# First hand-synchronised kernel for two masked graph-attention layers with residual and layer norm, spread over all five engines

A Trainium2 kernel in raw Bass, reviewed for correctness before it was run.

## The reference

~~~python
import numpy as np
import jax
import jax.numpy as jnp
def _softmax(x, axis=-1):
    return jax.nn.softmax(x, axis=axis)
def _gelu(x):
    return jax.nn.gelu(x, approximate=True)
def _silu(x):
    return jax.nn.silu(x)
def _sigmoid(x):
    return jax.nn.sigmoid(x)
def _layernorm(x, axis=-1, eps=1e-05):
    m = jnp.mean(x, axis=axis, keepdims=True)
    v = jnp.var(x, axis=axis, keepdims=True)
    return (x - m) / jnp.sqrt(v + eps)
def _scatter_add(tgt, idx, src, axis=0):
    return tgt.at[idx].add(src)
def _segment_sum(src, seg, n):
    return jax.ops.segment_sum(src, seg, n)
kernel_name = 'mk_adj_resnorm_d2_adj_r2_43e054'
def setup_inputs(seed: int=0):
    np.random.seed(seed)
    _w = jnp.asarray
    def _rec_inputs():
        import jax
        import jax.numpy as jnp
        _gk = jax.random.key(seed)
        x = -9.806e-05 + 1 * jax.random.normal(jax.random.fold_in(_gk, 1), (4096, 64), jnp.float32)
        _w = (1.0 + jnp.arange(4096, dtype=jnp.float32)) ** (-0.5)
        _w = _w / _w.mean()
        _pij = jnp.clip(0.00195312 * _w[:, None] * _w[None, :], 0.0, 1.0)
        _a = jax.random.uniform(jax.random.fold_in(_gk, 2), (4096, 4096)) < _pij
        adj = _a.astype(jnp.int32)
        return (x, adj)
    x, adj = _rec_inputs()
    def _L0_gnn_setup():
        import jax, jax.numpy as jnp
        import numpy as np
        ALPHA = 0.2
        NEG_BIG = -9000000000000000.0
        key = jax.random.key(seed)
        k1, k2, k3, k4, k5 = jax.random.split(key, 5)
        N, M, F_in, F_out = (4096, 4096, 64, 64)
        item_embs = jax.random.normal(k1, (N, F_in), dtype=jnp.float32)
        entity_embs = jax.random.normal(k2, (M, F_in), dtype=jnp.float32)
        adj = jax.random.randint(k3, (N, M), 0, 2, dtype=jnp.int32)
        W = jax.random.normal(k4, (F_in, F_out), dtype=jnp.float32)
        a = jax.random.normal(k5, (2 * F_out, 1), dtype=jnp.float32)
        return {'item_embs': item_embs, 'entity_embs': entity_embs, 'adj': adj, 'W': W, 'a': a}
    _L0_gnn_all = _L0_gnn_setup()
    _L0_gnn_in = {k: v for k, v in _L0_gnn_all.items() if k in ('entity_embs', 'W', 'a')}
    del _L0_gnn_all
    def _L1_gnn_setup():
        import jax, jax.numpy as jnp
        import numpy as np
        N = 4096
        F_IN = 64
        F_OUT = 64
        ALPHA = 0.2
        NEG_INF = -9000000000000000.0
        key = jax.random.key(seed)
        k1, k2, k3, k4 = jax.random.split(key, 4)
        h = jax.random.normal(k1, (N, F_IN), dtype=jnp.float32)
        adj = jax.random.randint(k2, (N, N), 0, 2, dtype=jnp.int32)
        W = jax.random.normal(k3, (F_OUT, F_IN), dtype=jnp.float32) * (1.0 / np.sqrt(F_IN))
        a = jax.random.normal(k4, (2 * F_OUT,), dtype=jnp.float32) * (1.0 / np.sqrt(2 * F_OUT))
        return {'h': h, 'adj': adj, 'W': W, 'a': a}
    _L1_gnn_all = _L1_gnn_setup()
    _L1_gnn_in = {k: v for k, v in _L1_gnn_all.items() if k in ('W', 'a')}
    del _L1_gnn_all
    return {'x': x, 'adj': adj, 'L0_gnn_entity_embs': _L0_gnn_in['entity_embs'], 'L0_gnn_W': _L0_gnn_in['W'], 'L0_gnn_a': _L0_gnn_in['a'], 'L1_gnn_W': _L1_gnn_in['W'], 'L1_gnn_a': _L1_gnn_in['a']}
def reference(x, adj, L0_gnn_entity_embs, L0_gnn_W, L0_gnn_a, L1_gnn_W, L1_gnn_a):
    import jax
    import jax.numpy as jnp
    def _L0_gnn_ref(item_embs, entity_embs, adj, W, a):
        import jax, jax.numpy as jnp
        import numpy as np
        ALPHA = 0.2
        NEG_BIG = -9000000000000000.0
        F_out = W.shape[1]
        Wh = item_embs @ W
        We = entity_embs @ W
        a1 = a[:F_out, 0]
        a2 = a[F_out:, 0]
        scores = (Wh @ a1)[:, None] + (We @ a2)[None, :]
        e = jnp.where(scores > 0, scores, ALPHA * scores)
        e = jnp.where(adj > 0, e, NEG_BIG)
        attention = jax.nn.softmax(e, axis=1)
        entity_emb_weighted = attention @ entity_embs
        h_prime = entity_emb_weighted + item_embs
        return jax.nn.elu(h_prime)
    def _L1_gnn_ref(h, adj, W, a):
        import jax, jax.numpy as jnp
        import numpy as np
        N = 4096
        F_IN = 64
        F_OUT = 64
        ALPHA = 0.2
        NEG_INF = -9000000000000000.0
        Wh = h @ W.T
        a1, a2 = (a[:F_OUT], a[F_OUT:])
        src = Wh @ a1
        dst = Wh @ a2
        e = jax.nn.leaky_relu(src[:, None] + dst[None, :], negative_slope=ALPHA)
        scores = jnp.where(adj > 0, e, NEG_INF)
        attention = jax.nn.softmax(scores, axis=1)
        h_prime = attention @ Wh
        return jax.nn.elu(h_prime)
    x = _layernorm(x + _L0_gnn_ref(x, L0_gnn_entity_embs, adj, L0_gnn_W, L0_gnn_a), axis=-1)
    x = _layernorm(x + _L1_gnn_ref(x, adj, L1_gnn_W, L1_gnn_a), axis=-1)
    return x
_drawn_inputs = setup_inputs
def setup_inputs(seed=0):
    import zlib
    import numpy as np
    out = dict(_drawn_inputs(seed))
    spreads = {}
    factors = {}
    for name, (base, spread) in spreads.items():
        noise = np.random.default_rng([zlib.crc32(name.encode()), seed]).standard_normal(out[name].shape)
        drawn = base * np.exp(spread * noise) if base else spread * noise
        out[name] = jnp.asarray(drawn.astype(out[name].dtype))
    for name, factor in factors.items():
        out[name] = (out[name] * factor).astype(out[name].dtype)
    return out
~~~

## The kernel

A first version; none has passed the check yet.

The kernel runs two graph-attention layers over 4096 nodes. Scores are laid out with neighbours on partitions and 1024 rows (eight row tiles) on the free axis. The edge mask and a per-row softmax offset are added in PSUM by TensorE, VectorE applies leaky ReLU as `max(0.8s, -0.8d)`, ScalarE takes the exponential with `d` as bias, and TensorE multiplies by the values with an extra ones column for the denominator. While one group of rows is scored, the next group's adjacency is loaded, masked and reduced to a row maximum. The previous group's normalisation, ELU and layer norm run on GpSimd at the same time.

~~~python
from contextlib import ExitStack
import concourse.bass as bass
from concourse import mybir
ALU = mybir.AluOpType
ACT = mybir.ActivationFunctionType
AX = mybir.AxisListType
F32 = mybir.dt.float32
BF16 = mybir.dt.bfloat16
I32 = mybir.dt.int32
U8 = mybir.dt.uint8
P = 128
SLOPE = 0.2
EPS = 1e-5
SHRINK = 2.0 ** -40
BIG = 2.0 ** 60
def two_attention_layers(nc, x, adj, e, eT, xT, w0T, a0, w1, w1T, a1, out):
    N, F = x.shape
    T = N // P
    GT = 8
    G = T // GT
    GW = GT * P
    H = N // 2
    BANK = 512
    VW = F + 1
    SIX = 6
    LEAD = GT // 2 * SIX
    with ExitStack() as ctx:
        def sb(name, shape, dt):
            return ctx.enter_context(nc.sbuf_tensor(name, shape, dt))
        def sem(name):
            return ctx.enter_context(nc.semaphore(name))
        absent = sb("absent", [P, 2 * GT, N], BF16)
        edges = sb("edges", [P, 2, H], I32)
        d_row = sb("d_row", [P, N], F32)
        s_row = sb("s_row", [P, 2, GW], F32)
        probs = sb("probs", [P, 2, GW], F32)
        nodes = sb("nodes", [P, T, F], F32)
        values = sb("values", [P, T, VW], F32)
        unused = sb("unused", [P, H], U8)
        u_rows = sb("u_rows", [P, GW], BF16)
        attended = sb("attended", [P, GT, VW], F32)
        tmp_a = sb("tmp_a", [P, GT, F], F32)
        tmp_b = sb("tmp_b", [P, GT, F], F32)
        ident = sb("ident", [P, P], F32)
        ident_b = sb("ident_b", [P, P], BF16)
        minus_big = sb("minus_big", [P, P], BF16)
        ones = sb("ones", [P, P], F32)
        ones_b = sb("ones_b", [P, P], BF16)
        value_sum = sb("value_sum", [P, VW], F32)
        d_col = sb("d_col", [P, T], F32)
        nd8_col = sb("nd8_col", [P, T], F32)
        s_col = sb("s_col", [P, T], F32)
        s8_col = sb("s8_col", [P, T], F32)
        s2_col = sb("s2_col", [P, T], F32)
        low = sb("low", [P, 2, GT], F32)
        lowest = sb("lowest", [P, GT], F32)
        empty = sb("empty", [P, 2, GT], F32)
        mz = sb("mz", [P, 6, GT], F32)
        u_parts = sb("u_parts", [P, GT, 3], BF16)
        dens = sb("dens", [P, 2, GT], F32)
        stats = sb("stats", [P, 4, GT], F32)
        half_neg = sb("half_neg", [P, GT], F32)
        w0T_sb = sb("w0T_sb", [F, F], F32)
        w1_sb = sb("w1_sb", [F, F], F32)
        a_sb = sb("a_sb", [F, 2, 2], F32)
        a_rep = tmp_a[0:F, 0:4, :].rearrange("f (l h) c -> f l (h c)", l=2)
        w_rep = sb("w_rep", [F, 2, P], F32)
        w_src = sb("w_src", [F, 2], F32)
        into1 = sb("into1", [F, F + 2], F32)
        turned = probs[0:F, :, 0:BANK]
        work = [ctx.enter_context(nc.psum_tensor(f"work{i}", [P, GW], F32)) for i in range(2)]
        acc = ctx.enter_context(nc.psum_tensor("acc", [P, 2, BANK], F32))
        misc = ctx.enter_context(nc.psum_tensor("misc", [P, 2, BANK], F32))
        eT_sb = absent[0:F, GT:GT + 2, :].rearrange("p a b -> p (a b)").bitcast(F32)
        xT_sb = absent[0:F, GT + 2:GT + 4, :].rearrange("p a b -> p (a b)").bitcast(F32)
        weights_in = sem("weights_in")
        nodes_in = sem("nodes_in")
        columns_in = sem("columns_in")
        chunk_in = [sem("chunk_in0"), sem("chunk_in1")]
        chunk_masked = sem("chunk_masked")
        consts_made = sem("consts_made")
        ones_made = sem("ones_made")
        reps_made = sem("reps_made")
        weights_done = sem("weights_done")
        weights_kept = sem("weights_kept")
        turned_done = sem("turned_done")
        turned_kept = sem("turned_kept")
        node_done = sem("node_done")
        node_kept = sem("node_kept")
        sum_done = sem("sum_done")
        sum_kept = sem("sum_kept")
        cols_made = sem("cols_made")
        row_low = sem("row_low")
        lowest_made = sem("lowest_made")
        pool_step = sem("pool_step")
        parts_made = sem("parts_made")
        diag_made = sem("diag_made")
        spread_done = sem("spread_done")
        spread_kept = sem("spread_kept")
        rows_done = sem("rows_done")
        rows_kept = sem("rows_kept")
        filled = sem("filled")
        scored = sem("scored")
        exped = sem("exped")
        used = sem("used")
        acc_kept = sem("acc_kept")
        den_made = sem("den_made")
        neg_made = sem("neg_made")
        neg_exped = sem("neg_exped")
        y_made = sem("y_made")
        mean_made = sem("mean_made")
        square_made = sem("square_made")
        var_made = sem("var_made")
        normed = sem("normed")
        stored = sem("stored")
        block = ctx.enter_context(nc.Block())
        def by_tile(a):
            return a.rearrange("(t p) f -> p t f", p=P)
        @block.sync
        def _(sp):
            for to, frm in ((w0T_sb[:, :], w0T), (w1_sb[:, :], w1), (into1[:, 0:F], w1T),
                            (a_sb[:, 0, :], a0), (a_sb[:, 1, :], a1)):
                sp.dma_start(to, frm).then_inc(weights_in, 16)
            sp.dma_start(eT_sb, eT).then_inc(columns_in, 16)
            sp.dma_start(xT_sb, xT).then_inc(columns_in, 16)
            def load_tile(layer, t, first):
                for half in range(2):
                    if not first:
                        sp.wait_ge(chunk_masked, 2 * T * layer + 2 * t + half - 1)
                    sp.dma_start(edges[:, half, :],
                                 adj[bass.ds(t * P, P), half * H:(half + 1) * H]
                                 ).then_inc(chunk_in[half], 16)
            load_tile(0, 0, True)
            sp.dma_start(nodes[:, :, :], by_tile(x)).then_inc(nodes_in, 16)
            sp.dma_start(values[:, :, 0:F], by_tile(e)).then_inc(nodes_in, 16)
            with sp.Fori(1, T) as t:
                load_tile(0, t, False)
            with sp.Fori(0, T) as t:
                load_tile(1, t, False)
            for g in range(G):
                sp.wait_ge(normed, G + g + 1)
                sp.dma_start(by_tile(out)[:, g * GT:(g + 1) * GT, :],
                             nodes[:, g * GT:(g + 1) * GT, :]).then_inc(stored, 16)
            sp.wait_ge(stored, 16 * G)
        @block.gpsimd
        def _(pool):
            steps = [0]
            def mine(ins):
                steps[0] += 1
                ins.then_inc(pool_step, 1)
                pool.wait_ge(pool_step, steps[0])
            mine(pool.memset(ident[:, :], 0.0))
            mine(pool.affine_select(out=ident[:, :], in_=ident[:, :], compare_op=ALU.not_equal,
                                    fill=1.0, base=0, pattern=[[-1, P]], channel_multiplier=1))
            mine(pool.tensor_copy(ident_b[:, :], ident[:, :]))
            mine(pool.tensor_scalar(minus_big[:, :], ident[:, :], -BIG, None, ALU.mult))
            pool.memset(half_neg[:, :], -0.5).then_inc(consts_made, 1)
            def columns(layer):
                pool.wait_ge(node_kept, 8 * (layer + 1))
                mine(pool.tensor_scalar(nd8_col[:, :], d_col[:, :], -(1 - SLOPE), None, ALU.mult))
                mine(pool.tensor_scalar(s8_col[:, :], s_col[:, :], 1 - SLOPE, None, ALU.mult))
                pool.tensor_scalar(s2_col[:, :], s_col[:, :], SLOPE, None,
                                   ALU.mult).then_inc(cols_made, 1)
                pool.wait_ge(cols_made, layer + 1)
            def diagonal(layer, g):
                n = layer * G + g
                if n >= 2:
                    pool.wait_ge(scored, T * (n - 1))
                pool.tensor_tensor(
                    s_row[:, n % 2, :].rearrange("p (k q) -> p k q", k=GT),
                    ident[:, :].unsqueeze(1).to_broadcast([P, GT, P]),
                    s8_col[:, g * GT:(g + 1) * GT].unsqueeze(2).to_broadcast([P, GT, P]),
                    ALU.mult).then_inc(diag_made, 1)
            def guard(layer, g):
                n = layer * G + g
                cols = slice(g * GT, (g + 1) * GT)
                pool.wait_ge(lowest_made, n + 1)
                mine(pool.tensor_scalar(empty[:, n % 2, :], lowest[:, :], 0.5, None, ALU.is_gt))
                mine(pool.tensor_scalar(mz[:, 0, :], lowest[:, :], -1.0 / SHRINK, None, ALU.mult))
                mine(pool.tensor_tensor(mz[:, 1, :], mz[:, 0, :], s_col[:, cols], ALU.add))
                mine(pool.tensor_scalar(mz[:, 2, :], mz[:, 1, :], 0.0, SLOPE, ALU.min, ALU.mult))
                mine(pool.tensor_scalar(mz[:, 3, :], mz[:, 1, :], 0.0, None, ALU.max))
                mine(pool.tensor_tensor(mz[:, 4, :], mz[:, 2, :], mz[:, 3, :], ALU.add))
                mine(pool.tensor_tensor(mz[:, 5, :], s2_col[:, cols], mz[:, 4, :], ALU.subtract))
                if n >= 1:
                    pool.wait_ge(rows_done, n)
                mine(pool.tensor_copy(u_parts[:, :, 0], mz[:, 5, :]))
                mine(pool.tensor_tensor(mz[:, 0, :], mz[:, 5, :], u_parts[:, :, 0], ALU.subtract))
                mine(pool.tensor_copy(u_parts[:, :, 1], mz[:, 0, :]))
                mine(pool.tensor_tensor(mz[:, 1, :], mz[:, 0, :], u_parts[:, :, 1], ALU.subtract))
                pool.tensor_copy(u_parts[:, :, 2], mz[:, 1, :]).then_inc(parts_made, 1)
                pool.wait_ge(parts_made, n + 1)
            def wide(column):
                return column.unsqueeze(2).to_broadcast([P, GT, F])
            def finish(layer, g):
                n = layer * G + g
                here = nodes[:, g * GT:(g + 1) * GT, :]
                pool.wait_ge(acc_kept, n + 1)
                if n == 0:
                    pool.wait_ge(nodes_in, 32)
                pool.wait_ge(sum_kept, layer + 1)
                mine(pool.tensor_tensor(
                    tmp_a[:, :, :], value_sum[:, 0:F].unsqueeze(1).to_broadcast([P, GT, F]),
                    wide(empty[:, n % 2, :]), ALU.mult))
                mine(pool.tensor_tensor(tmp_b[:, :, :], attended[:, :, 0:F], tmp_a[:, :, :], ALU.add))
                pool.wait_ge(den_made, 2 * (n + 1))
                mine(pool.tensor_tensor(tmp_a[:, :, :], tmp_b[:, :, :], wide(dens[:, 1, :]), ALU.mult))
                h, other = tmp_a, tmp_b
                if layer == 0:
                    mine(pool.tensor_tensor(tmp_b[:, :, :], tmp_a[:, :, :], here, ALU.add))
                    h, other = tmp_b, tmp_a
                pool.tensor_scalar(other[:, :, :], h[:, :, :], 0.0, None, ALU.min).then_inc(neg_made, 1)
                mine(pool.tensor_scalar(h[:, :, :], h[:, :, :], 0.0, -1.0, ALU.max, ALU.add))
                pool.wait_ge(neg_exped, n + 1)
                mine(pool.tensor_tensor(h[:, :, :], h[:, :, :], other[:, :, :], ALU.add))
                pool.tensor_tensor(here, here, h[:, :, :], ALU.add).then_inc(y_made, 1)
                pool.wait_ge(mean_made, n + 1)
                mine(pool.tensor_scalar(stats[:, 1, :], stats[:, 0, :], 1.0 / F, None, ALU.mult))
                mine(pool.tensor_tensor(here, here, wide(stats[:, 1, :]), ALU.subtract))
                pool.tensor_tensor(tmp_a[:, :, :], here, here, ALU.mult).then_inc(square_made, 1)
                pool.wait_ge(var_made, n + 1)
                mine(pool.tensor_scalar(stats[:, 3, :], stats[:, 2, :], 1.0 / F, EPS, ALU.mult, ALU.add))
                mine(pool.tensor_tensor(stats[:, 1, :], stats[:, 3, :], half_neg[:, :], ALU.pow))
                pool.tensor_tensor(here, here, wide(stats[:, 1, :]), ALU.mult).then_inc(normed, 1)
            for layer in range(2):
                columns(layer)
                diagonal(layer, 0)
                guard(layer, 0)
                for g in range(G):
                    if g + 1 < G:
                        diagonal(layer, g + 1)
                    if g > 0:
                        finish(layer, g - 1)
                    if g + 1 < G:
                        guard(layer, g + 1)
                finish(layer, G - 1)
        @block.scalar
        def _(act):
            def mask_chunk(layer, t, k, half):
                act.wait_ge(chunk_in[half], 16 * T * layer + 16 * (t + 1))
                nc.scalar.activation(absent[:, k, half * H:(half + 1) * H], edges[:, half, :],
                                     ACT.Relu, bias=1.0, scale=-1.0).then_inc(chunk_masked, 1)
            def exp_step(layer, g, jt, slot):
                act.wait_ge(scored, (layer * G + g) * T + jt + 1)
                nc.scalar.activation(probs[:, slot, :], probs[:, slot, :], ACT.Exp,
                                     bias=d_col[:, bass.ds(jt, 1)]).then_inc(exped, 1)
            def keep_node(layer):
                for c in range(T // 4):
                    tiles = slice(4 * c, 4 * c + 4)
                    act.wait_ge(node_done, 8 * layer + c + 1)
                    if layer == 0:
                        nc.scalar.copy(d_col[:, tiles], acc[:, c % 2, 0:4])
                        nc.scalar.copy(s_col[:, tiles], acc[:, c % 2, 4:8])
                    else:
                        got = acc[:, c % 2, 0:4 * (F + 2)].rearrange("p (t f) -> p t f", t=4)
                        nc.scalar.copy(values[:, tiles, 0:F], got[:, :, 0:F])
                        nc.scalar.copy(d_col[:, tiles], got[:, :, F])
                        nc.scalar.copy(s_col[:, tiles], got[:, :, F + 1])
                    nc.scalar.mul(d_row[:, c * BANK:(c + 1) * BANK], work[c % 2][:, 0:BANK],
                                  -SHRINK).then_inc(node_kept, 1)
            def keep_spread(n):
                act.wait_ge(spread_done, n + 1)
                nc.scalar.copy(s_row[:, n % 2, :], misc[:, :, :].rearrange("p a b -> p (a b)")
                               ).then_inc(spread_kept, 1)
            def keep_rows(n):
                act.wait_ge(rows_done, n + 1)
                at = 32 * (n % 2)
                nc.scalar.copy(u_rows[at:at + 3, :], misc[0:3, :, :].rearrange("p a b -> p (a b)")
                               ).then_inc(rows_kept, 1)
            def keep_sum(layer):
                act.wait_ge(sum_done, layer + 1)
                nc.scalar.copy(value_sum[:, :], misc[:, 0, 0:VW]).then_inc(sum_kept, 1)
            def keep_acc(n):
                act.wait_ge(used, T * (n + 1))
                nc.scalar.copy(attended[:, :, :].rearrange("p (a k) f -> p a (k f)", a=2),
                               acc[:, :, 0:4 * VW]).then_inc(acc_kept, 1)
            def exp_neg(layer, g):
                n = layer * G + g
                act.wait_ge(neg_made, n + 1)
                it = tmp_a if layer == 0 else tmp_b
                nc.scalar.activation(it[:, :, :], it[:, :, :], ACT.Exp).then_inc(neg_exped, 1)
            def group(layer, g):
                n = layer * G + g
                nxt = n + 1
                incoming = nxt < 2 * G
                nlayer, ng = nxt // G, nxt % G
                if incoming and nxt >= 2:
                    act.wait_ge(filled, T * (nxt - 1))
                def six(q, first):
                    for i in range(SIX):
                        exp_step(layer, g, q * SIX + i, i % 2)
                        if first and i == 0 and g > 0:
                            keep_acc(n - 1)
                        if incoming and i < 4:
                            k = q * 2 + i // 2
                            mask_chunk(nlayer, k + ng * GT, k + (nxt % 2) * GT, i % 2)
                six(0, True)
                with act.Fori(1, GT // 2) as q:
                    six(q, False)
                if g > 0:
                    exp_neg(layer, g - 1)
                if g + 1 < G:
                    keep_spread(n + 1)
                with act.Fori(LEAD // 2, T // 2) as q:
                    for i in range(2):
                        exp_step(layer, g, q * 2 + i, i)
                if g + 1 < G:
                    keep_rows(n + 1)
            keep_node(0)
            with act.Fori(0, GT) as k:
                for half in range(2):
                    mask_chunk(0, k, k, half)
            for layer in range(2):
                if layer == 1:
                    keep_node(1)
                keep_sum(layer)
                keep_spread(layer * G)
                keep_rows(layer * G)
                for g in range(G):
                    group(layer, g)
                keep_acc(layer * G + G - 1)
                exp_neg(layer, G - 1)
        @block.vector
        def _(dve):
            dve.memset(ones[:, :], 1.0).then_inc(ones_made, 1)
            dve.memset(ones_b[:, :], 1.0).then_inc(ones_made, 1)
            dve.wait_ge(ones_made, 2)
            dve.wait_ge(weights_in, 16 * 5)
            for layer in range(2):
                dve.tensor_scalar(a_rep[:, layer, :], ones[0:F, :], a_sb[:, layer, 1:2], None,
                                  ALU.mult).then_inc(reps_made, 1)
            dve.wait_ge(weights_done, 1)
            dve.tensor_copy(w_rep[:, 0, :], misc[0:F, 0, 0:P])
            dve.tensor_copy(w_rep[:, 1, :], misc[0:F, 0, P:2 * P])
            dve.tensor_copy(into1[:, F:F + 1], misc[0:F, 0, P:P + 1])
            dve.tensor_copy(into1[:, F + 1:F + 2], misc[0:F, 0, 2 * P + 1:2 * P + 2])
            dve.tensor_copy(w_src[:, 0:1], misc[0:F, 0, 2 * P:2 * P + 1]).then_inc(weights_kept, 1)
            dve.wait_ge(nodes_in, 32)
            dve.memset(values[:, :, F:F + 1], 1.0).then_inc(ones_made, 1)
            def lowest_of_chunk(layer, g, k, half):
                n = layer * G + g
                c = 2 * (n * GT + k) + half
                dve.wait_ge(chunk_masked, c + 1)
                if c > 0:
                    dve.wait_ge(row_low, c)
                dve.tensor_tensor_reduce(
                    out=unused[:, :], in0=absent[:, (n % 2) * GT + k, half * H:(half + 1) * H],
                    in1=d_row[:, half * H:(half + 1) * H], scale=1.0, scalar=BIG,
                    op0=ALU.add, op1=ALU.min,
                    accum_out=low[:, half, k:k + 1]).then_inc(row_low, 1)
            def lowest_of_group(layer, g):
                n = layer * G + g
                dve.wait_ge(row_low, 2 * GT * (n + 1))
                dve.tensor_tensor(lowest[:, :], low[:, 0, :], low[:, 1, :],
                                  ALU.min).then_inc(lowest_made, 1)
            def score_step(layer, g, jt):
                n = layer * G + g
                step = n * T + jt
                dve.wait_ge(filled, step + 1)
                if step >= 2:
                    dve.wait_ge(used, step - 1)
                dve.scalar_tensor_tensor(out=probs[:, jt % 2, :], in0=s_row[:, n % 2, :],
                                         scalar=nd8_col[:, jt:jt + 1], in1=work[jt % 2][:, :],
                                         op0=ALU.max, op1=ALU.add).then_inc(scored, 1)
            def denominator(layer, g):
                n = layer * G + g
                dve.wait_ge(acc_kept, n + 1)
                dve.scalar_tensor_tensor(out=dens[:, 0, :], in0=empty[:, n % 2, :], scalar=float(N),
                                         in1=attended[:, :, F], op0=ALU.mult,
                                         op1=ALU.add).then_inc(den_made, 1)
                dve.wait_ge(den_made, 2 * n + 1)
                dve.reciprocal(dens[:, 1, :], dens[:, 0, :]).then_inc(den_made, 1)
            def row_sums(layer, g, second):
                n = layer * G + g
                if not second:
                    dve.wait_ge(y_made, n + 1)
                    dve.tensor_reduce(stats[:, 0, :], nodes[:, g * GT:(g + 1) * GT, :], AX.X,
                                      ALU.add).then_inc(mean_made, 1)
                else:
                    dve.wait_ge(square_made, n + 1)
                    dve.tensor_reduce(stats[:, 2, :], tmp_a[:, :, :], AX.X,
                                      ALU.add).then_inc(var_made, 1)
            def turn_nodes():
                for c in range(T // 4):
                    dve.wait_ge(turned_done, c + 1)
                    dve.tensor_copy(turned[:, c % 2, :],
                                    misc[0:F, c % 2, :]).then_inc(turned_kept, 1)
            for layer in range(2):
                if layer == 1:
                    turn_nodes()
                dve.wait_ge(node_kept, 8 * (layer + 1))
                for k in range(GT):
                    for half in range(2):
                        lowest_of_chunk(layer, 0, k, half)
                lowest_of_group(layer, 0)
                dve.wait_ge(cols_made, layer + 1)
                for g in range(G):
                    dve.wait_ge(spread_kept, layer * G + g + 1)
                    for jt in range(T):
                        score_step(layer, g, jt)
                        if g > 0 and jt == 6:
                            denominator(layer, g - 1)
                        if g > 0 and jt == 27:
                            row_sums(layer, g - 1, False)
                        if g > 0 and jt == 30:
                            row_sums(layer, g - 1, True)
                        i = jt - 2
                        if g + 1 < G and 0 <= i < LEAD and i % 3 < 2:
                            lowest_of_chunk(layer, g + 1, i // 3, i % 3)
                        if g + 1 < G and i == LEAD:
                            lowest_of_group(layer, g + 1)
                denominator(layer, G - 1)
                row_sums(layer, G - 1, False)
                row_sums(layer, G - 1, True)
        @block.tensor
        def _(pe):
            pe.wait_ge(ones_made, 2)
            pe.wait_ge(weights_in, 16 * 5)
            pe.wait_ge(reps_made, 2)
            pe.matmul(misc[0:F, 0, 0:P], w0T_sb[:, :], a_rep[:, 0, :], start=True, stop=True)
            pe.matmul(misc[0:F, 0, P:2 * P], w1_sb[:, :], a_rep[:, 1, :], start=True, stop=True)
            pe.matmul(misc[0:F, 0, 2 * P:2 * P + 1], w0T_sb[:, :], a_sb[:, 0, 0:1],
                      start=True, stop=True)
            pe.matmul(misc[0:F, 0, 2 * P + 1:2 * P + 2], w1_sb[:, :], a_sb[:, 1, 0:1],
                      start=True, stop=True).then_inc(weights_done, 1)
            pe.wait_ge(weights_kept, 1)
            pe.wait_ge(columns_in, 32)
            def node0():
                for c in range(T // 4):
                    if c >= 2:
                        pe.wait_ge(node_kept, c - 1)
                    pe.matmul(work[c % 2][:, 0:BANK], w_rep[:, 0, :],
                              eT_sb[:, c * BANK:(c + 1) * BANK], start=True, stop=True)
                    for i in range(4):
                        t = 4 * c + i
                        pe.matmul(acc[:, c % 2, i:i + 1], eT_sb[:, t * P:(t + 1) * P],
                                  w_rep[:, 0, 0:1], start=True, stop=True)
                        last = pe.matmul(acc[:, c % 2, 4 + i:5 + i], xT_sb[:, t * P:(t + 1) * P],
                                         w_src[:, 0:1], start=True, stop=True)
                    last.then_inc(node_done, 1)
            def node1():
                pe.wait_ge(consts_made, 1)
                pe.wait_ge(acc_kept, G)
                for c in range(T // 4):
                    pe.wait_ge(normed, c // 2 + 1)
                    if c >= 2:
                        pe.wait_ge(turned_kept, c - 1)
                    for i in range(4):
                        last = pe.transpose(misc[0:F, c % 2, i * P:(i + 1) * P],
                                            nodes[:, 4 * c + i, :], ident[:, :])
                    last.then_inc(turned_done, 1)
                    pe.wait_ge(turned_kept, c + 1)
                    if c >= 2:
                        pe.wait_ge(node_kept, 8 + c - 1)
                    pe.matmul(work[c % 2][:, 0:BANK], w_rep[:, 1, :], turned[:, c % 2, :],
                              start=True, stop=True)
                    for i in range(4):
                        last = pe.matmul(acc[:, c % 2, i * (F + 2):(i + 1) * (F + 2)],
                                         turned[:, c % 2, i * P:(i + 1) * P], into1[:, :],
                                         start=True, stop=True)
                    last.then_inc(node_done, 1)
            def sum_values(layer):
                pe.wait_ge(node_kept, 8 * (layer + 1))
                pe.wait_ge(ones_made, 3)
                for t in range(T):
                    last = pe.matmul(misc[:, 0, 0:VW], ones[:, :], values[:, t, :],
                                     start=(t == 0), stop=(t == T - 1))
                last.then_inc(sum_done, 1)
                pe.wait_ge(sum_kept, layer + 1)
            def spread(n):
                pe.wait_ge(diag_made, n + 1)
                if n % G > 0:
                    pe.wait_ge(rows_kept, n)
                for b in range(2):
                    last = pe.matmul(misc[:, b, :], ones[:, :],
                                     s_row[:, n % 2, b * BANK:(b + 1) * BANK],
                                     start=True, stop=True)
                last.then_inc(spread_done, 1)
            def rows(n):
                pe.wait_ge(parts_made, n + 1)
                pe.wait_ge(spread_kept, n + 1)
                for k in range(GT):
                    last = pe.matmul(misc[0:3, k // 4, (k % 4) * P:(k % 4 + 1) * P],
                                     u_parts[:, k, :], ident_b[:, :], start=True, stop=True)
                last.then_inc(rows_done, 1)
                pe.wait_ge(rows_kept, n + 1)
            def fill(n, jt, slot, fresh):
                if not fresh:
                    pe.wait_ge(scored, n * T + jt - 1)
                at = 32 * (n % 2)
                for b in range(2):
                    cols = slice(b * BANK, (b + 1) * BANK)
                    pe.matmul(work[slot][:, cols], ones_b[at:at + 3, :], u_rows[at:at + 3, cols],
                              start=True, stop=False)
                    for k in range(4 * b, 4 * b + 4):
                        last = pe.matmul(work[slot][:, k * P:(k + 1) * P],
                                         absent[:, (n % 2) * GT + k, bass.ds(jt * P, P)],
                                         minus_big[:, :], start=False, stop=(k % 4 == 3))
                last.then_inc(filled, 1)
            def use(n, jt, slot, first):
                pe.wait_ge(exped, n * T + jt + 1)
                for k in range(GT):
                    last = pe.matmul(acc[:, k // 4, (k % 4) * VW:(k % 4 + 1) * VW],
                                     probs[:, slot, k * P:(k + 1) * P],
                                     values[:, bass.ds(jt, 1), :].rearrange("p a f -> p (a f)"),
                                     start=(first and k % 4 == 0), stop=False,
                                     skip_group_check=True)
                last.then_inc(used, 1)
            node0()
            for layer in range(2):
                if layer == 1:
                    node1()
                sum_values(layer)
                spread(layer * G)
                rows(layer * G)
                for g in range(G):
                    n = layer * G + g
                    for jt in range(2):
                        fill(n, jt, jt, n == 0)
                        if g > 0:
                            use(n - 1, T - 2 + jt, jt, False)
                    if g > 0:
                        pe.wait_ge(acc_kept, n)
                    for jt in range(2, 4):
                        fill(n, jt, jt % 2, False)
                        use(n, jt - 2, jt % 2, jt == 2)
                    with pe.Fori(2, LEAD // 2) as q:
                        for i in range(2):
                            fill(n, q * 2 + i, i, False)
                            use(n, q * 2 + i - 2, i, False)
                    if g + 1 < G:
                        spread(n + 1)
                    with pe.Fori(LEAD // 2, T // 2) as q:
                        for i in range(2):
                            fill(n, q * 2 + i, i, False)
                            use(n, q * 2 + i - 2, i, False)
                    if g + 1 < G:
                        rows(n + 1)
                for jt in range(T - 2, T):
                    use(layer * G + G - 1, jt, jt % 2, False)
def kernel(x, adj, L0_gnn_entity_embs, L0_gnn_W, L0_gnn_a, L1_gnn_W, L1_gnn_a):
    import numpy as _np
    import concourse.bacc as _bacc
    from concourse import mybir as _mybir
    from concourse.bass_utils import run_bass_kernel_spmd as _run
    nc = _bacc.Bacc("TRN2", target_bir_lowering=False, num_devices=1)
    x, e = _np.asarray(x), _np.asarray(L0_gnn_entity_embs)
    w0, w1 = _np.asarray(L0_gnn_W), _np.asarray(L1_gnn_W)
    given = {
        "x": x, "adj": _np.asarray(adj), "e": e,
        "eT": e.T, "xT": x.T,
        "w0T": w0.T, "a0": _np.asarray(L0_gnn_a).reshape(2, -1).T,
        "w1": w1, "w1T": w1.T, "a1": _np.asarray(L1_gnn_a).reshape(2, -1).T,
    }
    arrays, args = {}, []
    for name, a in given.items():
        a = _np.ascontiguousarray(a)
        arrays[f"in_{name}_dram"] = a
        args.append(nc.dram_tensor(f"in_{name}_dram", a.shape, _mybir.dt.from_np(a.dtype),
                                   kind="ExternalInput").ap())
    out = nc.dram_tensor("out_dram", x.shape, _mybir.dt.from_np(x.dtype), kind="ExternalOutput").ap()
    two_attention_layers(nc, *args, out)
    return _run(nc, [arrays], core_ids=[0]).results[0]["out_dram"]
~~~

## The check

The check is the build for the chip, then a run in the instruction-level simulator with its race detector on. The run must end, and the outputs must be finite and agree with the reference within bounds. The ways it can end:

A. it passes
B. a data race: two accesses to the same memory (SBUF, PSUM or DRAM) that nothing orders, a PSUM bank conflict among them
C. a semaphore race: a wait that different increments can meet, or an increment or clear that is not ordered with a wait and can change what the wait sees
D. deadlock or hang: instructions wait on each other for ever, whether the build finds the cycle, the simulator stops, or the run times out
E. NaN or inf turns up in an output or on the way
F. wrong values: finite, but they differ from the reference by more than the check allows
G. a read of memory that was never written or still holds another tile's data, or an access out of bounds
H. the build refuses the kernel: no space, an operand or instruction that the hardware rules do not allow, or a check of the builder such as low-precision accumulation
I. the chip stops the program with an error

## The review, before the run

**Space.** The SBUF tensors add up to 212,148 bytes per partition. Rounding each to 32 bytes gives about 212,256, against about 212,800 usable (about 208 KiB, the Trainium skill, "SBUF — State Buffer"). It fits narrowly, and only because `a_rep`, `eT_sb`, `xT_sb` and `turned` are aliases. PSUM is 2+2+2+2 banks, exactly eight.

**Aliases.**
- `eT_sb`/`xT_sb` occupy `absent` slots 8–11. ScalarE first masks into them in group 0, after `keep_node(0)` has seen all eight `node_done`.
- `turned` lies in `probs`. `node1` waits `acc_kept >= G`, so every layer 0 `use` is finished. Layer 1 scores wait on `filled`, which follows `node1` on TensorE.
- `a_rep` in `tmp_a` is long dead when `finish` first writes there.

**Adjacency stream.** Reloading `edges[half]` for tile t needs count 2(t-1)+half+1, and the wait is `2 * t + half - 1`. The layer 1 start gives 63+half, also right. There is one semaphore per half with one DMA in flight on each.

**`absent` halves.** Masking for `nxt` waits `filled >= T*(nxt-1)`, the last fill of group nxt-2. Fills of the new group follow `rows`, `parts_made`, `lowest_made` and all 16 `row_low`, hence all 16 masks.

**`work`, `probs`.** `fill` waits `scored >= n*T+jt-1`. `score_step` waits `used >= step-1`. Both are exactly the release of the slot two steps back.

**`acc`.** One `start` per bank clears the written bits, and the other three column ranges overwrite on first touch. Its evacuation waits `used >= T*(n+1)`, and TensorE waits `acc_kept` before the next first `use`.

**`misc`.** Sum, spread, rows and transposes are each released by a kept-semaphore before reuse.

**`attended`, `dens`, `empty`.** `keep_acc(n)` follows `exp_neg(n-1)`. That waits `neg_made`, which GpSimd raises only after reading `attended` and waiting `den_made`. `empty` has two slots.

**Deadlock.**
- VectorE needs mask c after score 2+3(c//2)+c%2. ScalarE does it after exp 6(c//4)+c%4, always earlier (c=15: 24 against 21).
- `row_sums` at jt 27 needs `exp_neg`, placed after exp 23.
- `guard(n+1)` needs `lowest_made` from jt 26. `keep_rows` comes after exp 31.
- At the layer change `normed` 4 needs only `keep_acc(3)`, `exp_neg(0,3)` and VectorE's tail, all ahead of `turn_nodes` and `keep_node(1)`. No cycle was found.

**Numerics.**
- 0.2s + d + max(0.8s, -0.8d) equals leaky(s+d).
- The offset is leaky(s + max d), so exponents stay near or below zero.
- Three bf16 parts carry an fp32 offset. Absent edges get -2^60 and exp gives 0.
- Empty rows do occur (expected degree falls to about 4). They give `lowest` near 1, numerator `value_sum` and denominator 4096, matching the uniform softmax.
- ELU and layer norm match the reference.

**Doubtful places.**
1. In `finish`, `pool.tensor_scalar(other..., h...).then_inc(neg_made, 1)` reads `h`, and the next GpSimd instruction overwrites `h` with no wait between them. This is the only unguarded same-engine pair found, and it deserves the least trust. It is write-after-read on identical partitions, and each Q7 core finishes its share of one instruction before the next (the Trainium skill, "GPSIMD Engine Reference"). It is likely safe on the machine, but a strict detector could object.
2. `fill` opens a group over 512 columns, continues in 128-column pieces and stops only on the last, without `skip_group_check`. This is sound if groups are tracked per bank, which is how the written bits are cleared (the Trainium skill, "PSUM — Partial Sum Buffer").
3. Build acceptance is unproven for `ALU.pow` on GpSimd, `tensor_tensor_reduce` with a uint8 output, the size-changing `bitcast`, and register-valued integer indices in `absent[:, k, ...]`.
4. The K=3 matmul at partition 32 starts on a legal row tile, with both operands on the same partitions.

No count or lifetime was found wrong. The remaining risk is what the builder and detector accept.

A 0.52, B 0.14, C 0.02, D 0.05, E 0.02, F 0.06, G 0.03, H 0.15, I 0.01

Forecast: A.

## The result

The version passed the check.

## Why

The run ended, every engine finished, and the outputs agreed with the reference. It did not isolate any one mechanism, so the reasons below come from the code.

**Score slots.** TensorE writes `work[slot]`, VectorE reads it into `probs`, ScalarE exponentiates in place, and TensorE reads `probs`. Step s reuses the slot of step s-2.
- `pe.wait_ge(scored, n * T + jt - 1)` holds until step s-2 has been scored.
- `dve.wait_ge(used, step - 1)` holds until step s-2 has been multiplied.

One less in the first wait would let TensorE write a PSUM bank that VectorE may still read. One less in the second would let a score overwrite weights still being read.

**Mask tiles.** Two sets of eight tiles alternate by group. ScalarE waits `filled` at `T * (nxt - 1)`, which covers every fill of group nxt-2. This wait is not the sole guard: `exp_step` of the group's first step stands before the first mask, and it needs `scored`, hence `filled`, past that same count. The same orders cover the half of `u_rows` that `keep_rows(n + 1)` rewrites.

**Adjacency chunks.** For t=1 in layer 0 the reload waits are 1 and 2, exactly the masks of tile 0. Each half has its own semaphore with one transfer in flight, so `16 * (t + 1)` cannot be met by another transfer's increments.

**Cross-engine order.** On VectorE, `row_sums(layer, g - 1, False)` stands after score 27 and before score 28. On ScalarE, `exp_neg(layer, g - 1)` stands after exp 23 and before exp 24. VectorE waits for `y_made`, which needs `neg_exped`, and ScalarE can supply that from scores VectorE has already produced. Had `exp_neg` stood after the exponentials of steps 24 to 31, ScalarE would need score 28 while VectorE waited for ScalarE, and neither could move.

At the group end, `rows(n + 1)` on TensorE follows fill 31 and use 29. It waits for `guard`, which follows `finish(layer, g - 1)` on GpSimd. That needs the VectorE sum placed after score 30, and score 30 needs fills up to 30 and uses up to 28, all placed before `rows(n + 1)`, so the chain closes.

**Accumulators.** In `use`, the first matmul of each `acc` bank carries `start`. The other three ranges find their bits clear and overwrite. A `start` on each k would be wrong even on the first step: each clears the bits of the whole bank, so on the next step the first three ranges would overwrite their sums instead of adding. One on later steps would discard partial sums too. In `fill`, the 512-column K=3 matmul starts the bank and the 128-column matmuls add to it.

**Numbers.**
- A present edge contributes 0 from the mask. An absent edge contributes -2^60, and its exponential is 0.
- A nonempty row's minimum is -2^-40 times its largest d, which is exact scaling.
- An empty row's minimum is about 1, so `empty` becomes 1. The result is `value_sum` over 4096, as the reference's uniform softmax gives. Without that branch its denominator would be zero.

**GpSimd pairs.** The unguarded overwrite of `h` after `neg_made` passed. So did `half_neg`, which GpSimd writes under `consts_made` and later reads in `ALU.pow` without waiting on that semaphore. So did `stats[:, 1, :]`, which the multiply under `normed` reads and the layer's next `finish` rewrites. Each keeps the same partitions, and no wait of GpSimd is on the earlier instruction's own semaphore; for `half_neg` and `stats[:, 1, :]` the waits of `mine` on later GpSimd instructions stand in between.

The run does not show why the detector accepted these pairs. It does not show how close the values came to the bounds. Every altered wait or placement above is not run.

## On a chip

The overwrite of `h` without its own wait rests on each Q7 core finishing its share of one instruction before starting the next, which the GPSIMD page named in the review states. The page does not say that a core's write has landed by then. From the code alone, results of `ALU.pow`, Exp and the fp32 matmuls on silicon, and behaviour under real engine timing, stay open, since no chip run is shown.

## The review in hindsight

The forecast was right. What decided it was counting each reuse wait against the slot it releases, together with the placement check of VectorE's masked minima and row sums against ScalarE's masks and `exp_neg`. The numbers hold: chunk 15 is consumed after score 24 and produced after exp 21, and the SBUF sum of 212,148 bytes matches the declarations.

The review called the overwrite of `h` "the only unguarded same-engine pair found". `pool.memset(half_neg[:, :], -0.5).then_inc(consts_made, 1)` has no wait on its own semaphore either: GpSimd itself never waits on `consts_made`, and the first `finish` reads `half_neg` in layer 0. That is a read after a write, the more dangerous direction. It is separated by many later instructions that GpSimd does wait for, and it covers the same partitions. Listing every GpSimd instruction not wrapped in `mine` would have shown it, and the overwrite of `stats[:, 1, :]` too, each with later waits of `mine` in between.

The 0.15 given to a build refusal was caution rather than a finding. The `ALU.pow`, uint8 output, `bitcast` and register-indexed operands were all accepted.

## What to carry to other kernels

In a hand-synchronised pipeline, work out for each reused slot which step last held it, and check that the wait, or an order already established, reaches that step's count after increment. Then lay the engines' program orders side by side and confirm that the other engine can reach the work each cross-engine wait needs without this engine's later steps. List separately every same-engine dependency without its own wait: on GpSimd, partitions written by a different core need a semaphore wait or an explicit drain, and on the same partitions a pair with no explicit drain between the two and no wait on the earlier instruction or on a later GpSimd instruction between the two, directly or through another engine that waited for it, rests on each core's own order alone, so put a wait there too.
